# A change to a kernel

A Trainium2 kernel in Tile for eight cores. Each change is traced through the code before it is run; then its result is given, and at the end why.

## The inputs

From the reference program:

~~~python
kernel_name = 'mk_audio_tower_d1_tok_aud1d1024_r4_db41bc'
~~~

The reference program's inputs, by name, type and shape, before any split over the cores:

~~~text
x: bfloat16 [16, 2048]
L0_tok_W_h: bfloat16 [32, 1024]
L0_tok_b_h: bfloat16 [1024]
L0_tok_W_o: bfloat16 [1024, 256]
L0_tok_b_o: bfloat16 [256]
L0_tok_W_r: bfloat16 [32, 256]
L0_tok_b_r: bfloat16 [256]
L0_attn_ln_gamma: bfloat16 [256]
L0_attn_ln_beta: bfloat16 [256]
L0_attn_W_qkv: bfloat16 [256, 768]
L0_attn_b_qkv: bfloat16 [768]
L0_attn_W_proj: bfloat16 [256, 256]
L0_attn_b_proj: bfloat16 [256]
L0_ffn_clip_x: bfloat16 [1]
L0_ffn_clip_down: bfloat16 [1]
L0_ffn_w_gate: bfloat16 [704, 256]
L0_ffn_w_up: bfloat16 [704, 256]
L0_ffn_w_down: bfloat16 [256, 704]
~~~

## The kernel

This version passes the check below.

~~~python
import concourse.bass as bass
import concourse.tile as tile
from concourse import mybir
from concourse.expressions import smin
from concourse.libnrt import PhysicalAddress, get_dma_mask_from_physical, logical_to_physical_core_id
from concourse.masks import make_identity
BF = mybir.dt.bfloat16
F32 = mybir.dt.float32
I8 = mybir.dt.int8
ACT = mybir.ActivationFunctionType
ALU = mybir.AluOpType
AX = mybir.AxisListType
SHARD = ("core_a", "core_b", "hbm")
GROUP = [list(range(8))]
EPS = 1e-5
CHUNKS = [(0, 0, 64), (0, 64, 128), (1, 0, 64), (1, 64, 128)]
def input_shard_spec():
    return {
        "x": (SHARD, None),
        "L0_ffn_w_down": (SHARD, None),
    }
def kernel(tc, ins, outs):
    nc = tc.nc
    out = outs[0]
    x = ins["x"]
    W_h, b_h = ins["L0_tok_W_h"], ins["L0_tok_b_h"]
    W_o, b_o = ins["L0_tok_W_o"], ins["L0_tok_b_o"]
    W_r, b_r = ins["L0_tok_W_r"], ins["L0_tok_b_r"]
    gamma, beta = ins["L0_attn_ln_gamma"], ins["L0_attn_ln_beta"]
    W_qkv, b_qkv = ins["L0_attn_W_qkv"], ins["L0_attn_b_qkv"]
    W_p, b_p = ins["L0_attn_W_proj"], ins["L0_attn_b_proj"]
    clip_x, clip_d = ins["L0_ffn_clip_x"], ins["L0_ffn_clip_down"]
    w_g, w_u, w_d = ins["L0_ffn_w_gate"], ins["L0_ffn_w_up"], ins["L0_ffn_w_down"]
    with (
        tc.sbuf_pool(name="c", bufs=1) as cp,
        tc.psum_pool(name="ph", bufs=1) as php,
        tc.psum_pool(name="pp", bufs=6) as pp,
        tc.manual_schedule(),
    ):
        def sb(shape, dt, name):
            return cp.tile(shape, dt, name=name)
        def ps(shape, dt, name):
            return pp.tile(shape, dt, name=name, tag="pp")
        ident = sb([128, 128], BF, "ident")
        identf = sb([128, 128], F32, "identf")
        xt = sb([128, 2, 16], BF, "xt")
        xaug = sb([128, 256], BF, "xaug")
        wh = sb([128, 1024], BF, "wh")
        zf = sb([128, 512], BF, "zf")
        wo = sb([128, 8, 256], BF, "wo")
        wr = sb([128, 256], BF, "wr")
        rows = sb([1, 768], BF, "rows")
        vb = sb([128, 256], BF, "vb")
        wqkv = sb([128, 2, 768], BF, "wqkv")
        wproj = sb([128, 3, 256], BF, "wproj")
        clip = sb([128, 2], BF, "clip")
        ce = sb([128, 2], F32, "ce")
        wgu = sb([128, 2, 256], BF, "wgu")
        wdn = sb([32, 704], BF, "wdn")
        ones = sb([128, 128], BF, "ones")
        epsb = sb([128, 2], F32, "epsb")
        wmine, wall = sb([128, 512], BF, "wmine"), sb([128, 8, 512], BF, "wall")
        dmine, dall = sb([128, 192], BF, "dmine"), sb([128, 8, 192], BF, "dall")
        gm1 = sb([128, 2], F32, "gm1")
        ev1 = sb([128, 8, 2], F32, "ev1")
        ev2 = sb([128, 8, 6], F32, "ev2")
        omine = [sb([128, 256], BF, f"omine{j}") for j in range(2)]
        oall = [sb([128, 8, 256], BF, f"oall{j}") for j in range(2)]
        mneg = [[sb([128, 4, 128], BF, f"mneg{j}{a}") for a in range(2)] for j in range(2)]
        vaug = [sb([128, 16, 17], BF, f"vaug{j}") for j in range(2)]
        wpad = sb([128, 2, 1024], BF, "wpad")
        qrow = sb([128, 16, 32], BF, "qrow")
        ha = sb([128, 2, 5, 128], F32, "ha")
        ha5 = sb([128, 128], F32, "ha5")
        hm = sb([128, 6], F32, "hm")
        def row(ap):
            return ap.rearrange("(o m) -> o m", o=1)
        def dma(eng, dst, src):
            eng.dma_start(dst, src)
        SP, ACTQ, POOLQ = nc.sync, nc.scalar, nc.gpsimd
        nc.vector.memset(wh[32:64, :], 0.0)
        nc.gpsimd.memset(wh[64:128, :], 0.0)
        nc.vector.memset(wr[32:64, :], 0.0)
        nc.vector.memset(wr[64:128, :], 0.0)
        nc.vector.memset(zf[:], 0.0)
        nc.vector.memset(xaug[:], 0.0)
        nc.vector.memset(xaug[0:34, :], 1.0)
        nc.vector.memset(wproj[:, 2, :], 0.0)
        nc.vector.memset(ones[:], 0.0)
        nc.vector.memset(ones[0:1, :], 1.0)
        nc.vector.memset(vb[:], 0.0)
        def fill(n, w=512):
            t = ps([128, 512], F32, "fill")
            for _ in range(n):
                nc.tensor.matmul(t[:, 0:w], zf[:, 0:128], zf[:, 0:w], start=True, stop=True)
        dma(ACTQ, wh[0:32, :], W_h[:, :])
        dma(ACTQ, wo[:], W_o.rearrange("(k p) h -> p k h", p=128))
        nc.scalar.preload_act_table_set("silu_and_others")
        dma(SP, xt[:], x.rearrange("j (n l) -> n j l", l=16))
        dma(SP, wh[32:33, :], row(b_h))
        dma(SP, wr[0:32, :], W_r[:, :])
        dma(SP, wr[32:33, :], row(b_r))
        dma(SP, wr[33:34, :], row(b_o))
        dma(SP, wproj[0:1, 2, :], row(b_p))
        dma(SP, rows[:, 0:256], row(gamma))
        dma(SP, rows[:, 256:512], row(beta))
        dma(SP, rows[:, 512:768], row(b_qkv[0:256]))
        dma(SP, wproj[:, 0:2, :], W_p.rearrange("(k p) c -> p k c", p=128))
        for c0, c1 in ((0, 64), (64, 96), (96, 128), (128, 160), (160, 192), (192, 256)):
            dma(SP, vb[0:1, c0:c1], row(b_qkv[512 + c0 : 512 + c1]))
        make_identity(nc, ident[:])
        dma(POOLQ, wdn[:], w_d[:, :])
        dma(POOLQ, wqkv[:], W_qkv.rearrange("(k p) c -> p k c", p=128))
        pid = nc.gpsimd.partition_id()
        row0 = smin(pid * 128, 576)
        dma(POOLQ, wgu[:, 0, :], w_g[bass.ds(row0, 128), :])
        dma(POOLQ, wgu[:, 1, :], w_u[bass.ds(row0, 128), :])
        dma(POOLQ, clip[:, 0:1], row(clip_x).broadcast_to([128, 1]))
        dma(POOLQ, clip[:, 1:2], row(clip_d).broadcast_to([128, 1]))
        nc.vector.memset(epsb[:, 0:1], EPS * EPS)
        nc.vector.memset(epsb[:, 1:2], EPS)
        for j in range(2):
            nc.vector.memset(vaug[j][:, :, 16:17], 1.0)
        hq = [sb([128, 6, 128], BF, f"hq{j}") for j in range(2)]
        for j in range(2):
            nc.gpsimd.memset(hq[j][64 - 64 * j : 128 - 64 * j, 5, :], 0.0)
        with tc.collective(
            replica_groups=GROUP, shared_outs=[wall[:], dall[:], ev1[:], ev2[:], oall[0][:], oall[1][:]], sems=8
        ) as cc:
            one = ones[0:1, 0:1]
            JS = [slice(0, 128), slice(128, 256)]
            fill(3, 256)
            pxt = ps([16, 256], BF, "pxt")
            for j in range(2):
                nc.tensor.transpose(pxt[:, JS[j]], xt[:, j, :], ident[:])
            nc.vector.tensor_copy(xaug[0:16, :], pxt[:])
            nc.vector.memset(wpad[:], 0.0)
            nc.vector.memset(qrow[:], 0.0)
            fill(1)
            hid = sb([128, 8, 256], BF, "hid")
            for k0, n in ((0, 1), (1, 2), (3, 2), (5, 2), (7, 1)):
                ph = ps([128, n, 256], F32, "ph")
                for b in range(n):
                    k = k0 + b
                    nc.tensor.matmul(ph[:, b, :], wh[:, k * 128 : k * 128 + 128], xaug[:], start=True, stop=True)
                nc.scalar.activation(hid[:, k0 : k0 + n, :], ph[:], ACT.Silu)
            nc.scalar.preload_act_table_set("natural_log_exp_and_others")
            hpv = [php.tile([128, 2, 256], F32, name=f"hps{j}") for j in range(2)]
            hps = [t[:, 0, :] for t in hpv]
            def tok_out(j):
                for k in range(7):
                    nc.tensor.matmul(hps[j], hid[:, k, JS[j]], wo[:, k, :], start=(k == 0), stop=False)
                nc.tensor.matmul(hps[j], xaug[:, JS[j]], wr[:], start=False, stop=False)
                nc.tensor.matmul(hps[j], hid[:, 7, JS[j]], wo[:, 7, :], start=False, stop=True)
            e16 = sb([128, 1], F32, "e16")
            for j in range(2):
                for a in range(2):
                    nc.gpsimd.memset(mneg[j][a][:], 0.0)
            nc.vector.tensor_reduce(e16[:], ident[:].rearrange("p (i d) -> p i d", i=4)[:, :, 16:17], axis=AX.XY, op=ALU.max)
            nc.vector.tensor_copy(identf[:], ident[:])
            wmx, winv, wsc = (sb([128, 3], F32, f"wmx{w}") for w in range(3))
            nc.vector.memset(wmx[:], 1.0)
            wgu8, wdn8 = sb([128, 2, 256], I8, "wgu8"), sb([32, 704], I8, "wdn8")
            wgub, wdnb = sb([128, 2, 256], BF, "wgub"), sb([32, 704], BF, "wdnb")
            def wquant(c):
                p = 32 if c == 1 else 128
                src, q8, dst = (wdn[:], wdn8[:], wdnb[:]) if c == 1 else (wgu[:, c // 2, :], wgu8[:, c // 2, :], wgub[:, c // 2, :])
                nc.gpsimd.tensor_scalar(q8, src, winv[0:p, c : c + 1], 1.0, ALU.mult, ALU.mult)
                nc.gpsimd.tensor_scalar(dst, q8, wsc[0:p, c : c + 1], 1.0, ALU.mult, ALU.mult)
            def wscale(c, p, src):
                nc.vector.tensor_reduce(wmx[0:p, c : c + 1], src, axis=AX.X, op=ALU.max, apply_absolute_value=True)
            def wscale_inv(c):
                nc.vector.tensor_scalar(wsc[:, c], wmx[:, c], 1.0 / 127.0, None, ALU.mult)
                wscale_recip(c)
            def wscale_recip(c):
                nc.vector.reciprocal(winv[:, c], wsc[:, c])
            wpm = sb([128, 3], F32, "wpm")
            wpc = sb([128, 3, 256], BF, "wpc")
            wscale(1, 32, wdn[:])
            tok_out(0)
            tok_out(1)
            gbp = ps([128, 8], F32, "gbp")
            gbc = sb([128, 8], F32, "gbc")
            for c in range(4):
                nc.tensor.matmul(gbp[:, c : c + 1], rows[:, c * 128 : c * 128 + 128], one, start=True, stop=True)
            def wpad_copy(kh):
                nc.vector.tensor_copy(
                    wpad[:, kh, :].rearrange("p (h d) -> p h d", d=32)[:, :, 0:16],
                    wqkv[:, kh, 0:512].rearrange("p (h d) -> p h d", d=16))
            def layernorm_bn(j, nm):
                st = sb([128, 6], F32, f"st{nm}{j}")
                nc.vector.bn_stats(st[:], hps[j])
                return st
            def layernorm_aggr(j, nm, st):
                mv = sb([128, 2], F32, f"mv{nm}{j}")
                nc.vector.bn_aggr(mv[:], st[:])
                return mv
            def layernorm_stats(j, nm):
                return layernorm_aggr(j, nm, layernorm_bn(j, nm))
            def rstd(j, mv, e1, e, nm):
                ln, rs = sb([128, 1], F32, f"ln{nm}{j}"), sb([128, 1], F32, f"rs{nm}{j}")
                nc.scalar.activation(ln[:], mv[:, 1:2], ACT.Ln, scale=e1, bias=epsb[:, e : e + 1])
                nc.scalar.activation(rs[:], ln[:], ACT.Exp, scale=-0.5)
                return rs
            xnT = [[sb([128, 128], BF, f"xnT{j}{kh}") for kh in range(2)] for j in range(2)]
            xc = [sb([128, 256], BF, f"xc{j}") for j in range(2)]
            diag = [sb([128, 128], BF, f"diag{j}") for j in range(2)]
            qT = [sb([128, 4, 128], BF, f"qT{j}") for j in range(2)]
            kT = [sb([128, 4, 128], BF, f"kT{j}") for j in range(2)]
            def center1(j, mv):
                nc.vector.tensor_scalar(xc[j][:], hps[j], mv[:, 0:1], None, ALU.subtract)
            def diag1(j, rs):
                nc.vector.tensor_scalar(diag[j][:], ident[:], rs[:], None, ALU.mult)
            def norm1_T(j):
                for kh in range(2):
                    pt = ps([128, 128], F32, "pt")
                    nc.tensor.matmul(pt[:], xc[j][:, kh * 128 : kh * 128 + 128], diag[j][:], start=True, stop=True)
                    if kh == 0 or j == 1:
                        nc.scalar.activation(xnT[j][kh][:], pt[:], ACT.Identity, scale=gbc[:, kh : kh + 1], bias=gbc[:, 2 + kh : 3 + kh])
                    else:
                        nc.vector.tensor_scalar(xnT[j][1][:], pt[:], gbc[:, 1:2], gbc[:, 3:4], ALU.mult, ALU.add)
            def q_or_k(j, m0, nm, n=4):
                pq = ps([128, n, 128], F32, nm)
                bias = j == 1 and m0 < 4
                for m in range(n):
                    c = (m0 + m) * 128
                    for kh in range(2):
                        nc.tensor.matmul(pq[:, m, :], wpad[:, kh, c : c + 128], xnT[j][kh][:], start=(kh == 0), stop=(kh == 1 and not bias))
                    if bias:
                        nc.tensor.matmul(pq[:, m, :], qrow[:, 4 * (m0 + m) : 4 * (m0 + m) + 4, :].rearrange("p h d -> p (h d)"), ones[:], start=False, stop=True)
                return pq
            def k_out(j, pk, m0=0, n=4):
                nc.scalar.activation(kT[j][:, m0 : m0 + n, :], pk[:], ACT.Identity, bias=e16[:])
            def q_out(j, pq, m0=0, n=4):
                if j == 0:
                    nc.vector.tensor_tensor(qT[j][:, m0 : m0 + n, :], pq[:], gbc[:, 4 + m0 : 4 + m0 + n].unsqueeze(2).broadcast_to([128, n, 128]), ALU.add)
                else:
                    nc.scalar.activation(qT[j][:, m0 : m0 + n, :], pq[:], ACT.Copy)
            def wp_mean(c):
                nc.scalar.activation(wpc[:, c, :], wproj[:, c, :], ACT.Copy, scale=-1.0 / 256.0, accum_out=wpm[:, c : c + 1])
            def wp_center():
                for c in range(3):
                    nc.gpsimd.tensor_scalar(wpc[:, c, :], wproj[:, c, :], wpm[:, c : c + 1], 1.0, ALU.add, ALU.mult)
            st0 = layernorm_bn(0, "a")
            wpad_copy(0)
            mv0 = layernorm_aggr(0, "a", st0)
            rs0 = rstd(0, mv0, 1.0 + EPS, 0, "a")
            wp_mean(2)
            wpad_copy(1)
            center1(0, mv0)
            nc.vector.tensor_copy(gbc[:, 0:4], gbp[:, 0:4])
            diag1(0, rs0)
            st1 = layernorm_bn(1, "a")
            nc.vector.tensor_copy(qrow[0:1, :, 0:16], rows[:, 512:768].rearrange("p (h d) -> p h d", d=16))
            norm1_T(0)
            nc.scalar.activation(ce[:], clip[:], ACT.Exp, scale=-1.0)
            fill(1)
            for m in range(4):
                nc.tensor.matmul(gbp[:, 4 + m : 5 + m], qrow[0:1, 4 * m : 4 * m + 4, :].rearrange("p h d -> p (h d)"), one, start=True, stop=True)
            fill(1, 256)
            mv1 = layernorm_aggr(1, "a", st1)
            rs1 = rstd(1, mv1, 1.0 + EPS, 0, "a")
            nc.vector.tensor_copy(gbc[:, 4:8], gbp[:, 4:8])
            center1(1, mv1)
            diag1(1, rs1)
            for m0 in (0, 2):
                k_out(0, q_or_k(0, 4 + m0, "pk", 2), m0, 2)
                q_out(0, q_or_k(0, m0, "pq", 2), m0, 2)
            norm1_T(1)
            for j in range(2):
                nc.tensor.matmul(hps[j], ones[:], wproj[:, 2, :], start=False, stop=False, skip_group_check=True)
            fill(1, 256)
            nc.vector.tensor_scalar(wsc[:, 1:2], wmx[:, 1:2], 1.0 / 127.0, None, ALU.mult)
            wscale(0, 128, wgu[:, 0, :])
            wscale_recip(slice(1, 2))
            wquant(1)
            wp_mean(0)
            def scores(j, i, s=None):
                s = s or ps([128, 4, 128], F32, "ps")
                sl = slice(32 * i, 32 * i + 16)
                for g in range(4):
                    nc.tensor.matmul(s[:, g, :], qT[j][sl, g, :], kT[j][sl, g, :], start=True, stop=True)
                return s
            def rowmax(j, i, s):
                mn = mneg[j][i // 2][:].rearrange("p g (i d) -> p g i d", d=32)
                nc.vector.tensor_reduce(mn[:, :, i, 16:17], s[:], axis=AX.X, op=ALU.max, negate=True)
            def values(j):
                pv = hpv[j][:, 1, :]
                for kh in range(2):
                    nc.tensor.matmul(pv, xnT[j][kh][:], wqkv[:, kh, 512:768], start=False, stop=False, skip_group_check=True)
                nc.tensor.matmul(pv, ones[:], vb[:, 0:256], start=False, stop=True, skip_group_check=True)
            def values_out(j):
                src = hpv[j][:, 1, :].rearrange("p (h d) -> p h d", d=16)
                nc.vector.tensor_copy(vaug[j][:, :, 0:16], src)
            pT = [[sb([128, 4, 128], BF, f"pT{j}{i}") for i in range(4)] for j in range(2)]
            q2 = [sb([128, 4, 128], BF, f"q2{j}") for j in range(2)]
            ctxn = [sb([128, 256], BF, f"ctxn{j}") for j in range(2)]
            ctxT = [sb([128, 2, 128], BF, f"ctxT{j}") for j in range(2)]
            def shift(j):
                pm = ps([128, 4, 128], F32, "pm")
                nc.tensor.matmul(pm[:], ident[:], qT[j][:], start=True, stop=False)
                return pm
            def shift_max(j, pm, a):
                for g in range(4):
                    nc.tensor.matmul(pm[:, g, :], mneg[j][a][:, g, :], ident[:], start=False, stop=(g == 3), skip_group_check=(a == 1))
            def q2_out(j, a, pm):
                rows = slice(64 * a, 64 * a + 64)
                if j and a:
                    nc.vector.tensor_copy(q2[j][rows], pm[rows])
                else:
                    nc.scalar.activation(q2[j][rows], pm[rows], ACT.Copy)
            def probs(j, i, s=None):
                s = s or ps([128, 4, 128], F32, "pst")
                sl = slice(32 * i, 32 * i + 17)
                for g in range(4):
                    nc.tensor.matmul(s[:, g, :], kT[j][sl, g, :], q2[j][sl, g, :], start=True, stop=True)
                return s
            def probs_out(j, i, s):
                nc.scalar.activation(pT[j][i][:], s[:], ACT.Exp, scale=0.25)
            pcs = {}
            def context(j, i):
                if i == 0:
                    pcs[j] = ps([128, 16, 17], F32, "pc")
                for g in range(4):
                    h = 4 * g + i
                    nc.tensor.matmul(pcs[j][:, h, :], pT[j][i][:, g, :], vaug[j][:, h, :], start=True, stop=True)
            den = [sb([128, 16], F32, f"den{j}") for j in range(2)]
            def normalize_den(j):
                nc.vector.reciprocal(den[j][:], pcs[j][:, :, 16])
            def normalize(j):
                nc.vector.scalar_tensor_tensor(
                    ctxn[j][:].rearrange("p (h d) -> p h d", d=16), den[j][:].unsqueeze(2).broadcast_to([128, 16, 16]),
                    1e12, pcs[j][:, :, 0:16], ALU.min, ALU.mult)
            pct = {}
            def project_T(j):
                project_T_mm(j)
                project_T_out(j)
            def project_T_mm(j):
                pct[j] = ps([128, 2, 128], BF, "pct")
                for kh in range(2):
                    nc.tensor.transpose(pct[j][:, kh, :], ctxn[j][:, kh * 128 : kh * 128 + 128], ident[:])
            def project_T_out(j):
                if j == 0:
                    nc.scalar.activation(ctxT[j][:], pct[j][:], ACT.Copy)
                else:
                    nc.vector.tensor_copy(ctxT[j][:], pct[j][:])
            def project(j):
                for kh in range(2):
                    nc.tensor.matmul(hps[j], ctxT[j][:, kh, :], wproj[:, kh, :], start=False, stop=(kh == 1), skip_group_check=True)
            x2 = [sb([128, 256], F32, f"x2{j}") for j in range(2)]
            mx = sb([128, 2], F32, "mx")
            def centered_start(j, nm):
                hc = ps([128, 256], F32, f"hc{nm}")
                nc.tensor.matmul(hc[:], ident[:], xc[j][:], start=True, stop=False)
                nc.tensor.matmul(hc[:], ones[:], wpc[:, 2, :], start=False, stop=False)
                return hc
            def centered(j, hc):
                for kh in range(2):
                    nc.tensor.matmul(hc[:], ctxT[j][:, kh, :], wpc[:, kh, :], start=False, stop=(kh == 1))
            def center2_max(j, hc):
                nc.vector.tensor_reduce(mx[:, j : j + 1], hc[:], axis=AX.X, op=ALU.max, apply_absolute_value=True)
            def norm2(j, hc, rs):
                nc.scalar.activation(x2[j][:], hc[:], ACT.Copy, scale=rs[:])
            s0 = [scores(0, i) for i in range(4)]
            for i in range(4):
                rowmax(0, i, s0[i])
            for m0 in (0, 2):
                k_out(1, q_or_k(1, 4 + m0, "pk", 2), m0, 2)
                q_out(1, q_or_k(1, m0, "pq", 2), m0, 2)
            pm0 = shift(0)
            shift_max(0, pm0, 0)
            s1 = [scores(1, 0)]
            q2_out(0, 0, pm0)
            wp_mean(1)
            wp_center()
            cident = [sb([128, 128], F32, f"cident{c}") for c in range(2)]
            rident = [sb([128, 128], F32, f"rident{j}") for j in range(2)]
            nc.gpsimd.tensor_scalar(ce[:], ce[:], 1.0, 127.0, ALU.add, ALU.mult)
            e0 = [ps([128, 4, 128], F32, "pst") for _ in range(2)]
            s1 += [ps([128, 4, 128], F32, "ps") for _ in range(2)]
            for i in range(1, 3):
                scores(1, i, s1[i])
            for i in range(2):
                probs(0, i, e0[i])
            shift_max(0, pm0, 1)
            probs_out(0, 0, e0[0])
            q2_out(0, 1, pm0)
            probs_out(0, 1, e0[1])
            for i in range(2):
                rowmax(1, i, s1[i])
                if i == 0:
                    nc.vector.tensor_scalar(wsc[:, 0:1], wmx[:, 0:1], 1.0 / 127.0, None, ALU.mult)
            wscale_recip(slice(0, 1))
            wquant(0)
            e0.append(ps([128, 4, 128], F32, "pst"))
            s1.append(ps([128, 4, 128], F32, "ps"))
            pm1 = shift(1)
            scores(1, 3, s1[3])
            shift_max(1, pm1, 0)
            probs(0, 2, e0[2])
            q2_out(1, 0, pm1)
            probs_out(0, 2, e0[2])
            e0.append(probs(0, 3))
            probs_out(0, 3, e0[3])
            for i in range(2, 4):
                rowmax(1, i, s1[i])
            wscale(2, 128, wgu[:, 1, :])
            nc.vector.tensor_scalar(wsc[:, 2:3], wmx[:, 2:3], 1.0 / 127.0, None, ALU.mult)
            fill(1, 256)
            shift_max(1, pm1, 1)
            e1 = [probs(1, i) for i in range(2)]
            values(0)
            q2_out(1, 1, pm1)
            wscale_recip(slice(2, 3))
            wquant(2)
            values_out(0)
            e1 += [probs(1, i) for i in range(2, 4)]
            values(1)
            values_out(1)
            for i in range(4):
                context(0, i)
            for i in range(4):
                probs_out(1, i, e1[i])
            normalize_den(0)
            normalize(0)
            wt = ps([128, 512], BF, "wt")
            def wt_T(w):
                for kh in range(2):
                    o = (w * 2 + kh) * 128
                    nc.tensor.transpose(wt[:, o : o + 128], wgub[:, w, kh * 128 : kh * 128 + 128], ident[:])
            for w in range(2):
                wt_T(w)
            for i in range(3):
                context(1, i)
            nc.scalar.activation(wmine[:], wt[:], ACT.Copy)
            inc = cc.remote_dma_broadcast_einops(wall[:], wmine[:], remote_sem=cc.sems[0], repeat="R p f -> S p R f")
            cc.wait_inc(cc.sems[0], inc, acquire=[wall[:]])
            context(1, 3)
            normalize_den(1)
            normalize(1)
            project_T_mm(0)
            project_T_out(0)
            hcA = [centered_start(j, "A") for j in range(2)]
            project_T_mm(1)
            project_T_out(1)
            nc.vector.reciprocal(ce[:], ce[:])
            centered(0, hcA[0])
            hcB = [centered_start(0, "B")]
            centered(1, hcA[1])
            centered(0, hcB[0])
            hcB.append(centered_start(1, "B"))
            centered(1, hcB[1])
            center2_max(0, hcB[0])
            ssq = [sb([128, 1], F32, f"ssq{j}") for j in range(2)]
            lnf = [sb([128, 1], F32, f"lnf{j}") for j in range(2)]
            rs0, rs1 = rs = [sb([128, 1], F32, f"rsf{j}") for j in range(2)]
            def square(j):
                nc.scalar.activation(x2[j][:], hcA[j][:], ACT.Square, accum_out=ssq[j][:])
            def var_ln(j):
                nc.scalar.activation(lnf[j][:], ssq[j][:], ACT.Ln, scale=1.0 / 256.0, bias=epsb[:, 1:2])
            def var_exp(j):
                nc.scalar.activation(rs[j][:], lnf[j][:], ACT.Exp, scale=-0.5)
            square(0)
            var_ln(0)
            square(1)
            var_exp(0)
            var_ln(1)
            var_exp(1)
            norm2(0, hcA[0], rs0)
            nc.gpsimd.tensor_scalar(cident[0][:], identf[:], ce[:, 0:1], 1.0, ALU.mult, ALU.mult)
            nc.gpsimd.tensor_scalar(rident[0][:], cident[0][:], rs0[:], 1.0, ALU.mult, ALU.mult)
            nc.gpsimd.tensor_scalar(cident[1][:], identf[:], ce[:, 1:2], 1.0, ALU.mult, ALU.mult)
            pmx1 = [ps([128, 128], F32, "pmx1") for _ in range(2)]
            nc.tensor.matmul(pmx1[0][:], mx[:, 0:1].broadcast_to([128, 128]), rident[0][:], start=True, stop=True)
            center2_max(1, hcB[1])
            nc.vector.tensor_scalar(rident[1][:], cident[0][:], rs1[:], None, ALU.mult)
            nc.tensor.matmul(pmx1[1][:], mx[:, 1:2].broadcast_to([128, 128]), rident[1][:], start=True, stop=True)
            for j in range(2):
                nc.vector.tensor_reduce(gm1[:, j : j + 1], pmx1[j][:], axis=AX.X, op=ALU.max)
            norm2(1, hcA[1], rs1)
            nc.scalar.preload_act_table_set("silu_and_others")
            def get_scale(ev, nm):
                g = sb([128, 2], F32, f"g{nm}")
                nc.vector.tensor_reduce(g[:, 0:1], ev[:], axis=AX.XY, op=ALU.max)
                nc.vector.reciprocal(g[:, 1:2], g[:, 0:1])
                return g[:, 0:1], g[:, 1:2]
            px2 = [ps([128, 256], F32, f"px2{kh}") for kh in range(2)]
            x2T = sb([128, 2, 256], F32, "x2T")
            inc = cc.remote_dma_broadcast_einops(ev1[:], gm1[:], remote_sem=cc.sems[1], repeat="R p f -> S p R f")
            cc.wait_inc(cc.sems[1], inc, acquire=[ev1[:]])
            for kh in range(2):
                for j in range(2):
                    nc.tensor.transpose(px2[kh][:, JS[j]], x2[j][:, kh * 128 : kh * 128 + 128], identf[:])
            project(0)
            project(1)
            nc.vector.tensor_copy(x2T[:, 0, :], px2[0][:])
            nc.scalar.activation(x2T[:, 1, :], px2[1][:], ACT.Copy)
            dt = ps([128, 192], BF, "dt")
            for t in range(5):
                nc.tensor.transpose(dt[:, 32 * t : 32 * t + 32], wdnb[:, 128 * t : 128 * t + 128], ident[0:32, 0:32])
            for j in range(2):
                nc.tensor.transpose(dt[64 * j : 64 * j + 64, 160:192], wdnb[:, 640:704], ident[0:32, 0:32])
            fill(1)
            sx, inv = get_scale(ev1, "1")
            fill(2)
            fill(1, 128)
            x8 = [sb([128, 256], I8, f"x8{kh}") for kh in range(2)]
            xq = [sb([128, 256], BF, f"xq{kh}") for kh in range(2)]
            nc.vector.tensor_scalar(x8[0][:], x2T[:, 0, :], inv, None, ALU.mult)
            nc.scalar.activation(x8[1][:, 0:128], x2T[:, 1, 0:128], ACT.Copy, scale=inv)
            nc.vector.tensor_scalar(x8[1][:, 128:256], x2T[:, 1, 128:256], inv, None, ALU.mult)
            nc.vector.tensor_copy(xq[0][:], x8[0][:])
            nc.scalar.activation(xq[1][:, 0:128], x8[1][:, 0:128], ACT.Copy)
            nc.vector.tensor_copy(xq[1][:, 128:256], x8[1][:, 128:256])
            nc.vector.tensor_copy(dmine[:], dt[:])
            inc = cc.remote_dma_broadcast_einops(dall[:], dmine[:], remote_sem=cc.sems[3], repeat="R p f -> S p R f")
            cc.wait_inc(cc.sems[3], inc, acquire=[dall[:]])
            sg = sb([128, 6, 256], F32, "sg")
            up = sb([128, 2, 256], F32, "up")
            def absmax(t):
                src = ha5[:] if t == 5 else ha[:, :, t, :]
                nc.vector.tensor_reduce(hm[:, t : t + 1], src, axis=AX.X if t == 5 else AX.XY, op=ALU.max, apply_absolute_value=True)
            def split(ap):
                return ap.rearrange("p (j n) -> p j n", j=2)
            ON_POOL = (1, 3)
            AFTER = {0: (0,), 2: (1, 2), 5: (4, 3, 5)}
            for t in range(6):
                n = 256 if t < 5 else 128
                pgu = []
                for w in range(2):
                    pg = ps([128, n], F32, "pgu")
                    pgu.append(pg[:])
                    for j in range(1 if t < 5 else 2):
                        for kh in range(2):
                            o = (w * 2 + kh) * 128
                            if t < 5:
                                dst, wt_, src = pg[:], wall[:, t, o : o + 128], xq[kh][:]
                            else:
                                dst, wt_, src = pg[64 * j : 64 * j + 64], wall[:, t, o + 64 : o + 128], xq[kh][:, JS[j]]
                            nc.tensor.matmul(dst, wt_, src, start=(kh == 0), stop=(kh == 1), skip_group_check=(t == 5))
                nc.scalar.activation(sg[:, t, 0:n], pgu[0], ACT.Silu, scale=sx)
                if t in ON_POOL:
                    u = up[:, ON_POOL.index(t), :]
                    nc.scalar.activation(u, pgu[1], ACT.Copy)
                    nc.gpsimd.tensor_tensor(ha[:, :, t, :], split(u), split(sg[:, t, :]), ALU.mult)
                elif t < 5:
                    nc.vector.tensor_tensor(ha[:, :, t, :], split(pgu[1]), split(sg[:, t, :]), ALU.mult)
                else:
                    nc.vector.tensor_tensor(ha5[:], pgu[1], sg[:, t, 0:n], ALU.mult)
                for k in AFTER.get(t, ()):
                    absmax(k)
            inc = cc.remote_dma_broadcast_einops(ev2[:], hm[:], remote_sem=cc.sems[2], repeat="R p f -> S p R f")
            cc.wait_inc(cc.sems[2], inc, acquire=[ev2[:]])
            r2, g2 = sb([128, 1], F32, "r2"), sb([128, 2], F32, "g2")
            nc.vector.tensor_reduce(r2[:], ev2[:], axis=AX.XY, op=ALU.max)
            fill(9)
            pmx2 = ps([128, 128], F32, "pmx2")
            nc.tensor.matmul(pmx2[:], r2[:].broadcast_to([128, 128]), cident[1][:], start=True, stop=True)
            sh, inv2 = g2[:, 0:1], g2[:, 1:2]
            nc.vector.tensor_reduce(sh, pmx2[:], axis=AX.X, op=ALU.max)
            nc.vector.reciprocal(inv2, sh)
            fill(4)
            shx = sb([128, 1], F32, "shx")
            nc.vector.tensor_scalar(shx[:], sh, sx, None, ALU.mult)
            h8 = [sb([128, 6, 128], I8, f"h8{j}") for j in range(2)]
            for j in range(2):
                half = slice(64 * j, 64 * j + 64)
                for src, dst, f in ((ha[:, j], h8[j], inv2), (h8[j], hq[j], shx[:])):
                    src5 = ha5[half] if dst is h8[j] else h8[j][half, 5, :]
                    nc.gpsimd.tensor_scalar(dst[half, 5, :], src5, f[half], 1.0, ALU.mult, ALU.mult)
                    nc.scalar.activation(dst[:, 3 + j : 5, :], src[:, 3 + j : 5, :], ACT.Copy, scale=f)
                    for t0, t1 in ((0, 1), (1, 3)) if j == 0 else ((0, 4),):
                        nc.vector.tensor_scalar(dst[:, t0:t1, :], src[:, t0:t1, :], f, None, ALU.mult)
            for sent in (wmine, gm1, dmine, hm):
                nc.gpsimd.memset(sent[0:1, 0:1], 0.0)
            out_r = out.rearrange("(r j) n d -> j n r d", j=2)
            def route(arm, rank):
                src, dst = (logical_to_physical_core_id(arm.logical - arm.logical % 8 + r) for r in (rank, 0))
                return PhysicalAddress.from_phys(dst), get_dma_mask_from_physical(src, dst)
            for j in range(2):
                for n, t in enumerate(((0, 5, 1, 2, 3, 4), (5, 4, 0, 1, 2, 3))[j]):
                    nc.tensor.matmul(hps[j].rearrange("p (r c) -> p r c", r=8), hq[j][:, t, :], dall[:, :, 32 * t : 32 * t + 32], start=False, stop=(n == 5), skip_group_check=True)
                nc.scalar.activation(omine[j][:], hps[j], ACT.Copy)
                nc.sync.dma_start(out_r[j][:, 0, :], omine[j][:])
            ET = mybir.EngineType
            for arm in tc.SwitchCoreId([ET.Pool, ET.SP], n=128):
                rank = arm.logical % 8
                for c, (j, lo, hi) in enumerate(CHUNKS):
                    h = slice(lo, hi)
                    if rank:
                        pa, mask = route(arm, rank)
                        cc.remote_dma(oall[j][h, rank, :], omine[j][h], remote_sem=cc.sems[4 + c], pid=pa.pnc, routing_id=pa.rid, dma_engine_mask=mask)
                    else:
                        total = sum(route(arm, r)[1].bit_count() for r in range(1, 8))
                        cc.wait_inc(cc.sems[4 + c], total, acquire=[oall[j][h]])
                        nc.sync.dma_start(out_r[j][h, 1:8, :], oall[j][h, 1:8, :])
~~~

## The check

Each version is built for the chip and then run in the instruction-level simulator with its race detector on. The run must end, and the outputs must be finite and agree with the reference within bounds. A version can fail by a data race, a semaphore race, a deadlock, NaN or inf, wrong values, a read of memory that it has not written, or a refusal by the build. The simulator fills memory that was never written with NaN and refuses most reads of bytes that still belong to an earlier tile. Tile gives a tile its slot at its first write; tiles of one tag take their slots in the order in which the code first writes them, while other ready work may be reordered; a deadlock over slots is found when the kernel is built.

## Change 1, to the kernel above

~~~diff
--- before.py
+++ after.py
@@ -452,22 +452,21 @@
             centered(1, hcB[1])
             center2_max(0, hcB[0])
             ssq = [sb([128, 1], F32, f"ssq{j}") for j in range(2)]
+            rs0, rs1 = rs = [sb([128, 1], F32, f"rsf{j}") for j in range(2)]
             lnf = [sb([128, 1], F32, f"lnf{j}") for j in range(2)]
-            rs0, rs1 = rs = [sb([128, 1], F32, f"rsf{j}") for j in range(2)]
+            mhalf = sb([128, 1], F32, "mhalf")
+            nc.gpsimd.memset(mhalf[:], -0.5)
             def square(j):
-                nc.scalar.activation(x2[j][:], hcA[j][:], ACT.Square, accum_out=ssq[j][:])
-            def var_ln(j):
-                nc.scalar.activation(lnf[j][:], ssq[j][:], ACT.Ln, scale=1.0 / 256.0, bias=epsb[:, 1:2])
-            def var_exp(j):
-                nc.scalar.activation(rs[j][:], lnf[j][:], ACT.Exp, scale=-0.5)
+                nc.scalar.activation(x2[j][:], hcA[j][:], ACT.Square, scale=1.0 / 16.0, accum_out=ssq[j][:])
+            def inv_std(j):
+                nc.gpsimd.tensor_scalar(lnf[j][:], ssq[j][:], EPS, 1.0, ALU.add, ALU.mult)
+                nc.gpsimd.tensor_tensor(rs[j][:], lnf[j][:], mhalf[:], ALU.pow)
             square(0)
-            var_ln(0)
             square(1)
-            var_exp(0)
-            var_ln(1)
-            var_exp(1)
+            inv_std(0)
             norm2(0, hcA[0], rs0)
             nc.gpsimd.tensor_scalar(cident[0][:], identf[:], ce[:, 0:1], 1.0, ALU.mult, ALU.mult)
+            inv_std(1)
             nc.gpsimd.tensor_scalar(rident[0][:], cident[0][:], rs0[:], 1.0, ALU.mult, ALU.mult)
             nc.gpsimd.tensor_scalar(cident[1][:], identf[:], ce[:, 1:2], 1.0, ALU.mult, ALU.mult)
             pmx1 = [ps([128, 128], F32, "pmx1") for _ in range(2)]
~~~

### Trace

1. The hunk, line by line.
 - The `rs0, rs1 = rs = [...]` line moves above `lnf`; names `rsf0`, `rsf1` and shapes `[128, 1]` F32 are unchanged.
 - New tile `mhalf`, `[128, 1]` F32, in pool `c`, filled by `nc.gpsimd.memset(mhalf[:], -0.5)`.
 - `square(j)` gains `scale=1.0 / 16.0`; it still reads PSUM `hcA[j]` and writes `x2[j]` and `ssq[j]`.
 - `var_ln` and `var_exp` (ScalarE) go; `inv_std` (two GpSimd instructions on `ssq`, `lnf`, `mhalf`, `rs`) replaces them.
 - New order: square 0, square 1, `inv_std(0)`, `norm2(0)`, `cident[0]`, `inv_std(1)`, `rident[0]`, `cident[1]`. No semaphore or PSUM tile is added.

2. The moved allocation. Does anything read an older `rs0`? The name was bound earlier to the tile from `rstd(0, mv0, ...)`, and `rs1` to the tile from `rstd(1, mv1, ...)`; their readers `diag1(0, rs0)` and `diag1(1, rs1)` stand far above. After the rebinding the readers are `norm2(0, hcA[0], rs0)`, `rident[0]`, `rident[1]` and `norm2(1, hcA[1], rs1)`. All stand below the `tensor_tensor` that writes `rs[j][:]` for their j. The closure in `inv_std` uses the list `rs`, which holds the same two tiles. No stale name.

3. `mhalf`. Its writer is the memset over all 128 partitions and the single column. Its readers are the two `tensor_tensor` calls, both later in text and on the same engine. The Trainium skill's GPSIMD page warns that consecutive Pool instructions are no barrier between the Q7 cores when one reads partitions another core wrote. Here core k writes and reads partitions 16k to 16k+15 in every one of these instructions, with no cross-partition access. Tile also records the read-after-write. The bytes are written before the first read, under the same tile.

4. The arithmetic of `square`. The activation computes `func(scale * in + bias)`, so each element becomes (x/16)² = x²/256, and `accum_out` sums 256 of them: ssq = Σx²/256, the variance of the centred row. Before, Ln had `scale=1.0 / 256.0` on Σx² and bias `epsb[:, 1:2]`, which holds `EPS`. Now `tensor_scalar(..., EPS, 1.0, ALU.add, ALU.mult)` gives (var + 1e-5)·1. Same argument, with no second division by 256 left behind.
 Does the changed scale leak through `x2[j]`? `square` writes x²/256 there, where it was x². The next writer is `norm2`, which overwrites the whole `[128, 256]` tile with `hc * rs`, and the transposes into `px2` come after both `norm2` calls. No reader sees the scaled squares.

5. The power. `tensor_tensor(rs, lnf, mhalf, ALU.pow)` is in0 to the power in1: (var + EPS)^(-0.5). Before it was exp(-0.5·ln(var + EPS)). Is a swapped operand possible? With `lnf` first the base is the variance; the passing code's two-input calls elsewhere are commutative, so they do not show it, but base before exponent is the textual order of the call. NaN from a negative base needs var + EPS < 0; a sum of squares plus 1e-5 is at least 1e-5, giving at most about 316. Finite.

6. Legality on GpSimd. `ssq`, `lnf`, `mhalf`, `rs` are all SBUF and F32, so the rule that GpSimd cannot access PSUM is kept; the PSUM operand `hcA[j]` stays with ScalarE. `tensor_scalar` with two immediates has the same form as `nc.gpsimd.tensor_scalar(ce[:], ce[:], 1.0, 127.0, ALU.add, ALU.mult)`. The open question is `ALU.pow` in a GpSimd `tensor_tensor`: the Trainium skill does not say which ALU operations that instruction takes there. The printed lines hold no refusal. The exponent being materialised as a tile of identical shape makes the operand shapes legal without broadcasting. This remains the residual risk.

7. Cycles. ScalarE: square 0, square 1, `norm2(0)`, `norm2(1)`. GpSimd: memset, `inv_std(0)`, `cident[0]`, `inv_std(1)`, `rident[0]`, `cident[1]`.
 - `inv_std(0)` waits on square 0, which waits on `centered(0, hcA[0])`, earlier on TensorE.
 - `norm2(0)` waits on `rs0`; GpSimd needs only squares to reach it.
 - `cident[0]` waits on `nc.vector.reciprocal(ce[:], ce[:])`, earlier on VectorE than `center2_max(0, ...)`.
 - `inv_std(1)` waits on square 1, which precedes `norm2(0)` on ScalarE.
 - `rident[0]` then feeds `pmx1[0]`, and `rident[1]` on VectorE needs `cident[0]` and `rs1`, both produced without waiting on VectorE's later work.
 The graph has no back edge.

8. Slots of tag `pp`, six buffers. The order near here is `pct` 0, `hcA` 0, `hcA` 1, `pct` 1, `hcB` 0, `hcB` 1, `pmx1` 0, `pmx1` 1, `px2` 0, `px2` 1. The two `pmx1` tiles and the two `px2` tiles need four released slots. `pct` 0 and `pct` 1 release after their copies, `hcB` 0 and 1 after `center2_max`, and `hcA` 0 and 1 after their `norm2`. None of those last readers waits on `pmx1` 1 or `px2`: `norm2(1)` needs `rs1` from `inv_std(1)`, which precedes `rident[0]`. Even if `pmx1[1]` took the slot of `hcA[0]`, `norm2(0)` needs only `rs0`. So the slot sequence drains.

9. Removed instructions. `var_ln` was the only reader of `epsb[:, 1:2]`; an unread write is harmless, and `epsb[:, 0:1]` still feeds `rstd`. Table sets: Square ran under the `natural_log_exp_and_others` load before too, Copy is in every set, and the Silu preload still follows `norm2(1)`. No Exp or Ln is left between the two.

10. Races. PSUM banks `hcA[j]` are read by the same ScalarE instructions as before, and GpSimd never touches them. The new cross-engine edges ScalarE to GpSimd (`ssq`) and GpSimd to ScalarE/VectorE (`rs`) run over ordinary tiles, so Tile emits their semaphores. The four-byte column of `mhalf` is never sent remotely, and growth is one small slot in pool `c`.

11. Weighing. No wrong scale, stale name, unwritten read, cycle or unordered pair was found. The riskiest new access is `nc.gpsimd.tensor_tensor(rs[j][:], lnf[j][:], mhalf[:], ALU.pow)`. Its inputs are closed by the memset and the `tensor_scalar` above it; its operation's acceptance by the build is not shown. The forecast is a pass, with a build refusal as the runner-up.

Verdict before the run: it passes the check (chance of passing: 83 in 100).

### Result

The version passed the check.

## Why change 1 passed

A near version was refused by the build:

~~~text
AssertionError: tensor_scalar on nc.gpsimd: op0=add and op1=pow must each be one of bypass, add, subtract, mult, max, min, is_equal, is_gt, is_ge, is_le, is_lt, the Pool engine's TENSOR_SCALAR op set (neuron-cc: NCC_IXCG966 "Instruction engine check failed (Pool)"; a bit-vector op pair is a Vector-engine-only form there, NCC_IBIR766). not_equal and the bit-vector ops run on nc.vector.tensor_scalar; divide, pow, mod and abs_max on neither engine's tensor_scalar
~~~

From that version to this one:

~~~diff
--- before.py
+++ after.py
@@ -454,8 +454,12 @@
             ssq = [sb([128, 1], F32, f"ssq{j}") for j in range(2)]
             rs0, rs1 = rs = [sb([128, 1], F32, f"rsf{j}") for j in range(2)]
+            lnf = [sb([128, 1], F32, f"lnf{j}") for j in range(2)]
+            mhalf = sb([128, 1], F32, "mhalf")
+            nc.gpsimd.memset(mhalf[:], -0.5)
             def square(j):
                 nc.scalar.activation(x2[j][:], hcA[j][:], ACT.Square, scale=1.0 / 16.0, accum_out=ssq[j][:])
             def inv_std(j):
-                nc.gpsimd.tensor_scalar(rs[j][:], ssq[j][:], EPS, -0.5, ALU.add, ALU.pow)
+                nc.gpsimd.tensor_scalar(lnf[j][:], ssq[j][:], EPS, 1.0, ALU.add, ALU.mult)
+                nc.gpsimd.tensor_tensor(rs[j][:], lnf[j][:], mhalf[:], ALU.pow)
             square(0)
             square(1)
~~~

The place most likely to break was the power on GpSimd. The near version wrote `nc.gpsimd.tensor_scalar(rs[j][:], ssq[j][:], EPS, -0.5, ALU.add, ALU.pow)`, and the build refused it: the message lists the Pool engine's TENSOR_SCALAR op set, which has `add` and `mult` but no `pow`, and says that `pow` runs on neither engine's `tensor_scalar`. That rule comes from the message.

This version keeps only `ALU.add, ALU.mult` in the `tensor_scalar` and moves the power to `nc.gpsimd.tensor_tensor(rs[j][:], lnf[j][:], mhalf[:], ALU.pow)`. That is another instruction, outside the list quoted, and the passing build shows that it is accepted. It needs its exponent as a tensor; `nc.gpsimd.memset(mhalf[:], -0.5)` writes all of it before either call.

The values hold by the code. `scale=1.0 / 16.0` is applied before Square, so `accum_out` gives Σx²/256; adding `EPS` and raising to -0.5 gives what Ln, with its `scale=1.0 / 256.0`, and Exp gave. The scaled squares left in `x2[j]` are overwritten by `norm2` before the transposes read them. `hcA[j]`, in PSUM, is still read by ScalarE, so GpSimd touches only SBUF.

On a chip. No chip run of this version is shown, and a pass in the simulator leaves that open.

The trace in hindsight. The forecast was right. Step 6 decided it: it kept every Pool operand in SBUF, separated `tensor_scalar` from the power, and left `pow` in `tensor_tensor` open; the result settles that doubt. It also settles the operand order doubted in step 5, since an exchanged base and exponent would give other values.

Step 8 has the order of first writes right: "`pct` 0, `hcA` 0, `hcA` 1, `pct` 1, `hcB` 0, `hcB` 1, `pmx1` 0". `centered_start(0, "B")` comes before `centered(1, hcA[1])`, but that call only adds to `hcA` 1, which was already started.

Step 8's "need four released slots" is right: two `pmx1` and two `px2` tiles follow six, and six are the buffers.

Step 9's "No Exp or Ln is left between the two" holds from `square(0)` to the Silu preload; between the preload of `natural_log_exp_and_others` and the Silu preload, `rstd` still uses Ln and Exp, and `probs_out` still uses Exp.

To carry over. When arithmetic moves to GpSimd, check each ALU op against the op set of the exact instruction that carries it: here `pow` is refused in `tensor_scalar` and accepted in `tensor_tensor` with the exponent in a written SBUF tile.
